# Scatter of edge aggregates in four turns: semaphores, the per-turn counts that the node update waits for, and how those counts are made

A Trainium2 kernel in raw Bass, reviewed for correctness before it was run.

## The reference

~~~python
import numpy as np
import jax
import jax.numpy as jnp
def _softmax(x, axis=-1):
    return jax.nn.softmax(x, axis=axis)
def _gelu(x):
    return jax.nn.gelu(x, approximate=True)
def _silu(x):
    return jax.nn.silu(x)
def _sigmoid(x):
    return jax.nn.sigmoid(x)
def _layernorm(x, axis=-1, eps=1e-05):
    m = jnp.mean(x, axis=axis, keepdims=True)
    v = jnp.var(x, axis=axis, keepdims=True)
    return (x - m) / jnp.sqrt(v + eps)
def _scatter_add(tgt, idx, src, axis=0):
    return tgt.at[idx].add(src)
def _segment_sum(src, seg, n):
    return jax.ops.segment_sum(src, seg, n)
kernel_name = 'mk_gnn_resnorm_d2_gnn_r32_a7576c'
def setup_inputs(seed: int=0):
    np.random.seed(seed)
    _w = jnp.asarray
    def _rec_inputs():
        import jax
        import jax.numpy as jnp
        _gk = jax.random.key(seed)
        x = -0.0001006 + 1 * jax.random.normal(jax.random.fold_in(_gk, 1), (50000, 96), jnp.float32)
        src = jax.random.randint(jax.random.fold_in(_gk, 2), (25000,), 0, 50000, jnp.int32)
        dst = jax.random.randint(jax.random.fold_in(_gk, 3), (25000,), 0, 50000, jnp.int32)
        _o = jnp.argsort(dst, stable=True)
        src = src[_o]
        dst = dst[_o]
        edge_attr_32 = 0.000196303 + 1.00016 * jax.random.normal(jax.random.fold_in(_gk, 11), (25000, 32), jnp.float32)
        edge_attr_96 = 5.93493e-05 + 1.00006 * jax.random.normal(jax.random.fold_in(_gk, 12), (25000, 96), jnp.float32)
        return (x, src, dst, edge_attr_32, edge_attr_96)
    x, src, dst, edge_attr_32, edge_attr_96 = _rec_inputs()
    def _L0_gnn_setup():
        import jax, jax.numpy as jnp
        import numpy as np
        N, E = (50000, 25000)
        ND, ED = (96, 32)
        def _gelu(x):
            return jax.nn.gelu(x, approximate=False)
        key = jax.random.key(seed)
        ks = jax.random.split(key, 16)
        s = lambda fan_in: 1.0 / np.sqrt(fan_in)
        inp = {'x': jax.random.normal(ks[0], (N, ND), jnp.float32), 'edge_index': jax.random.randint(ks[1], (2, E), 0, N, jnp.int32), 'edge_attr': jax.random.normal(ks[2], (E, ED), jnp.float32), 'mW1': jax.random.uniform(ks[3], (ND + ED, ND), jnp.float32, -s(ND + ED), s(ND + ED)), 'mb1': jnp.zeros((ND,), jnp.float32), 'mW2': jax.random.uniform(ks[4], (ND, ND), jnp.float32, -s(ND), s(ND)), 'mb2': jnp.zeros((ND,), jnp.float32), 'gW1': jax.random.uniform(ks[5], (ND + ED, ND), jnp.float32, -s(ND + ED), s(ND + ED)), 'gb1': jnp.zeros((ND,), jnp.float32), 'gW2': jax.random.uniform(ks[6], (ND, 1), jnp.float32, -s(ND), s(ND)), 'gb2': jnp.zeros((1,), jnp.float32), 'uW1': jax.random.uniform(ks[7], (2 * ND, ND), jnp.float32, -s(2 * ND), s(2 * ND)), 'ub1': jnp.zeros((ND,), jnp.float32), 'uW2': jax.random.uniform(ks[8], (ND, ND), jnp.float32, -s(ND), s(ND)), 'ub2': jnp.zeros((ND,), jnp.float32), 'ln_g': jnp.ones((ND,), jnp.float32), 'ln_b': jnp.zeros((ND,), jnp.float32)}
        return inp
    _L0_gnn_all = _L0_gnn_setup()
    _L0_gnn_in = {k: v for k, v in _L0_gnn_all.items() if k in ('mW1', 'mb1', 'mW2', 'mb2', 'gW1', 'gb1', 'gW2', 'gb2', 'uW1', 'ub1', 'uW2', 'ub2', 'ln_g', 'ln_b')}
    del _L0_gnn_all
    def _L1_gnn_setup():
        import jax, jax.numpy as jnp
        import numpy as np
        N_NODES = 50000
        N_EDGES = 25000
        IN_DIM = 96
        NUM_HEADS = 8
        HEAD_DIM = IN_DIM // NUM_HEADS
        key = jax.random.key(seed)
        ks = jax.random.split(key, 11)
        s = 1.0 / np.sqrt(IN_DIM)
        return {'x': jax.random.normal(ks[0], (N_NODES, IN_DIM), dtype=jnp.float32), 'edge_index': jax.random.randint(ks[1], (2, N_EDGES), 0, N_NODES, dtype=jnp.int64), 'edge_attr': jax.random.normal(ks[2], (N_EDGES, IN_DIM), dtype=jnp.float32), 'Wq': jax.random.normal(ks[3], (IN_DIM, IN_DIM), dtype=jnp.float32) * s, 'bq': jax.random.normal(ks[4], (IN_DIM,), dtype=jnp.float32) * s, 'Wk': jax.random.normal(ks[5], (IN_DIM, IN_DIM), dtype=jnp.float32) * s, 'bk': jax.random.normal(ks[6], (IN_DIM,), dtype=jnp.float32) * s, 'We': jax.random.normal(ks[7], (IN_DIM, IN_DIM), dtype=jnp.float32) * s, 'be': jax.random.normal(ks[8], (IN_DIM,), dtype=jnp.float32) * s, 'Wv': jax.random.normal(ks[9], (IN_DIM, IN_DIM), dtype=jnp.float32) * s, 'bv': jax.random.normal(ks[10], (IN_DIM,), dtype=jnp.float32) * s}
    _L1_gnn_all = _L1_gnn_setup()
    _L1_gnn_in = {k: v for k, v in _L1_gnn_all.items() if k in ('Wq', 'bq', 'Wk', 'bk', 'We', 'be', 'Wv', 'bv')}
    del _L1_gnn_all
    return {'x': x, 'src': src, 'dst': dst, 'edge_attr_32': edge_attr_32, 'edge_attr_96': edge_attr_96, 'L0_gnn_mW1': _L0_gnn_in['mW1'], 'L0_gnn_mb1': _L0_gnn_in['mb1'], 'L0_gnn_mW2': _L0_gnn_in['mW2'], 'L0_gnn_mb2': _L0_gnn_in['mb2'], 'L0_gnn_gW1': _L0_gnn_in['gW1'], 'L0_gnn_gb1': _L0_gnn_in['gb1'], 'L0_gnn_gW2': _L0_gnn_in['gW2'], 'L0_gnn_gb2': _L0_gnn_in['gb2'], 'L0_gnn_uW1': _L0_gnn_in['uW1'], 'L0_gnn_ub1': _L0_gnn_in['ub1'], 'L0_gnn_uW2': _L0_gnn_in['uW2'], 'L0_gnn_ub2': _L0_gnn_in['ub2'], 'L0_gnn_ln_g': _L0_gnn_in['ln_g'], 'L0_gnn_ln_b': _L0_gnn_in['ln_b'], 'L1_gnn_Wq': _L1_gnn_in['Wq'], 'L1_gnn_bq': _L1_gnn_in['bq'], 'L1_gnn_Wk': _L1_gnn_in['Wk'], 'L1_gnn_bk': _L1_gnn_in['bk'], 'L1_gnn_We': _L1_gnn_in['We'], 'L1_gnn_be': _L1_gnn_in['be'], 'L1_gnn_Wv': _L1_gnn_in['Wv'], 'L1_gnn_bv': _L1_gnn_in['bv']}
def reference(x, src, dst, edge_attr_32, edge_attr_96, L0_gnn_mW1, L0_gnn_mb1, L0_gnn_mW2, L0_gnn_mb2, L0_gnn_gW1, L0_gnn_gb1, L0_gnn_gW2, L0_gnn_gb2, L0_gnn_uW1, L0_gnn_ub1, L0_gnn_uW2, L0_gnn_ub2, L0_gnn_ln_g, L0_gnn_ln_b, L1_gnn_Wq, L1_gnn_bq, L1_gnn_Wk, L1_gnn_bk, L1_gnn_We, L1_gnn_be, L1_gnn_Wv, L1_gnn_bv):
    import jax
    import jax.numpy as jnp
    def _L0_gnn_ref(x, edge_index, edge_attr, mW1, mb1, mW2, mb2, gW1, gb1, gW2, gb2, uW1, ub1, uW2, ub2, ln_g, ln_b):
        import jax, jax.numpy as jnp
        import numpy as np
        N, E = (50000, 25000)
        ND, ED = (96, 32)
        def _gelu(x):
            return jax.nn.gelu(x, approximate=False)
        src, dst = (edge_index[0], edge_index[1])
        edge_input = jnp.concatenate([x[src], edge_attr], axis=-1)
        messages = _gelu(edge_input @ mW1 + mb1) @ mW2 + mb2
        gates = jax.nn.sigmoid(_gelu(edge_input @ gW1 + gb1) @ gW2 + gb2)
        aggregated = jax.ops.segment_sum(messages * gates, dst, num_segments=x.shape[0])
        combined = jnp.concatenate([x, aggregated], axis=-1)
        update = _gelu(combined @ uW1 + ub1) @ uW2 + ub2
        h = x + update
        mu = jnp.mean(h, axis=-1, keepdims=True)
        var = jnp.mean(jnp.square(h - mu), axis=-1, keepdims=True)
        return (h - mu) * jax.lax.rsqrt(var + 1e-05) * ln_g + ln_b
    def _L1_gnn_ref(x, edge_index, edge_attr, Wq, bq, Wk, bk, We, be, Wv, bv):
        import jax, jax.numpy as jnp
        import numpy as np
        N_NODES = 50000
        N_EDGES = 25000
        IN_DIM = 96
        NUM_HEADS = 8
        HEAD_DIM = IN_DIM // NUM_HEADS
        N = x.shape[0]
        H, D = (NUM_HEADS, HEAD_DIM)
        Q_h = (x @ Wq + bq).reshape(N, H, D)
        K_h = (x @ Wk + bk).reshape(N, H, D)
        V_h = (x @ Wv + bv).reshape(N, H, D)
        E = (edge_attr @ We + be).reshape(-1, H, D)
        src_idx = edge_index[0]
        dst_idx = edge_index[1]
        src = K_h[src_idx]
        dest = Q_h[dst_idx]
        score = src * dest / jnp.sqrt(jnp.asarray(D, x.dtype))
        score = score * E
        score = jnp.exp(jnp.clip(score.sum(-1, keepdims=True), -5.0, 5.0))
        msg = V_h[src_idx] * score
        wV = jax.ops.segment_sum(msg, dst_idx, num_segments=N)
        Z = jax.ops.segment_sum(score, dst_idx, num_segments=N)
        h_out = wV / (Z + 1e-06)
        return h_out.reshape(N, H * D)
    edge_index = jnp.stack([src, dst])
    x = _layernorm(x + _L0_gnn_ref(x, edge_index, edge_attr_32, L0_gnn_mW1, L0_gnn_mb1, L0_gnn_mW2, L0_gnn_mb2, L0_gnn_gW1, L0_gnn_gb1, L0_gnn_gW2, L0_gnn_gb2, L0_gnn_uW1, L0_gnn_ub1, L0_gnn_uW2, L0_gnn_ub2, L0_gnn_ln_g, L0_gnn_ln_b), axis=-1)
    x = _layernorm(x + _L1_gnn_ref(x, edge_index, edge_attr_96, L1_gnn_Wq, L1_gnn_bq, L1_gnn_Wk, L1_gnn_bk, L1_gnn_We, L1_gnn_be, L1_gnn_Wv, L1_gnn_bv), axis=-1)
    return x
_drawn_inputs = setup_inputs
def setup_inputs(seed=0):
    import zlib
    import numpy as np
    out = dict(_drawn_inputs(seed))
    spreads = {'L0_gnn_mb1': (0.0, 2.0),
     'L0_gnn_mb2': (0.0, 2.0),
     'L0_gnn_gb1': (0.0, 2.0),
     'L0_gnn_ub1': (0.0, 0.439),
     'L0_gnn_ub2': (0.0, 0.1),
     'L0_gnn_ln_g': (1.0, 0.2),
     'L0_gnn_ln_b': (0.0, 0.1)}
    factors = {'edge_attr_32': 8.0,
     'L0_gnn_mW1': 8.0,
     'L0_gnn_mW2': 8.0,
     'L0_gnn_gW1': 8.0,
     'L0_gnn_gW2': 8.0,
     'L1_gnn_bq': 6.228,
     'L1_gnn_bk': 6.401,
     'L1_gnn_be': 5.57}
    for name, (base, spread) in spreads.items():
        noise = np.random.default_rng([zlib.crc32(name.encode()), seed]).standard_normal(out[name].shape)
        drawn = base * np.exp(spread * noise) if base else spread * noise
        out[name] = jnp.asarray(drawn.astype(out[name].dtype))
    for name, factor in factors.items():
        out[name] = (out[name] * factor).astype(out[name].dtype)
    return out
~~~

## The kernel before

This version passed the check below.

Parts that the change does not touch are left out, as marked.

~~~python
from contextlib import ExitStack
import numpy as np
import concourse.bass as bass
from concourse import mybir
P = 128
N, E, D, DE = 50000, 25000, 96, 32
HEADS = 8
HD = D // HEADS
DH = D + HEADS
EJ = 4
EROWS = P * EJ
EGROUPS = -(-E // EROWS)
EFULL = EGROUPS - 1
ETAIL = E - EFULL * EROWS
ETAIL_J, ETAIL_P = ETAIL // P, ETAIL % P
ETILES = EGROUPS * EJ
TQ = 96
TFULL, TTAIL = E // P, E % P
NJ = 8
NROWS = P * NJ
NGROUPS = -(-N // NROWS)
ZJ = 10
ZSTEPS = -(-N // (P * ZJ))
XSLOTS = 4
AHEAD = 24
EDGE_LEAD, LEAD, LEAD_LATER, BEHIND = 8, 4, 2, 7
EA_FROM = (0, 1, 5, 16, 27, 38, EGROUPS)
NEEDS = 4
GTURNS = 4
FAR = 1 << 20
BANK = 512
MAGIC = 0x5F3759DF
EPS = 1e-5
F32 = mybir.dt.float32
I32 = mybir.dt.int32
ALU = mybir.AluOpType
ACT = mybir.ActivationFunctionType
assert TTAIL == ZSTEPS
assert EGROUPS == NGROUPS and 2 * TQ < TFULL < ETILES and ETAIL_P
assert BEHIND > LEAD and AHEAD > LEAD
def per_slot(i, slots=2):
    return 16 * (i // slots + 1)
def of_group(g, turns=2):
    return 16 * EJ * (g // turns + 1)
def build(nc, x, src, dst, ea32, ea96, mW1, mb1, mW2, mb2, gW1, gb1, gW2, gb2, uW1, ub1, uW2, ub2,
          ln_g, ln_b, Wq, bq, Wk, bk, We, be, Wv, bv, ident_c, heads_c, spare_c, bounds_c, out):
    with ExitStack() as ctx:
        def sb(name, shape, dt=F32):
            return ctx.enter_context(nc.sbuf_tensor(name, shape, dt))
        def sem(name):
            return ctx.enter_context(nc.semaphore(name))
        agg_d = nc.dram_tensor("agg_d", [ZSTEPS * P * ZJ, D], F32).ap()
        x1_d = agg_d[0:N, :]
        cont_d = nc.dram_tensor("cont_d", [1, EGROUPS * EROWS + EJ], F32).ap()
        ident = sb("ident", [P, P])
        heads = sb("heads", [D, DH])
        mW1s, gW1s = sb("mW1s", [P, D]), sb("gW1s", [P, D])
        mW2s, gW2c, gW2s = sb("mW2s", [D + 1, D]), sb("gW2c", [D, 1]), sb("gW2s", [D, D])
        uW1x, uW1a, uW2s = sb("uW1x", [D, D]), sb("uW1a", [D, D]), sb("uW2s", [D + 1, D])
        mW2T, mU = sb("mW2T", [D, D + 1]), sb("mU", [D + 1, D])
        centre = sb("centre", [D, D])
        uW2m = sb("uW2m", [D + 1, 2])
        Wqs, Wks, Wes, Wvs = sb("Wqs", [D, D]), sb("Wks", [D, D]), sb("Wes", [D, D]), sb("Wvs", [D, DH])
        mb1s, gb1s, gb2s, ub1s = (sb(n, [D, 1]) for n in ("mb1s", "gb1s", "gb2s", "ub1s"))
        bqs, bks, bes, bvs = sb("bqs", [D, 1]), sb("bks", [D, 1]), sb("bes", [D, 1]), sb("bvs", [DH, 1])
        lng, lnb = sb("lng", [P, D]), sb("lnb", [P, D])
        zeros = sb("zeros", [P, ZJ * D])
        src_i = sb("src_i", [P, EGROUPS, EJ], I32)
        group_dst = sb("group_dst", [1, EGROUPS + 1])
        starts_ends = sb("starts_ends", [1, 2, NGROUPS])
        ones, beside = sb("ones", [NGROUPS, NGROUPS]), sb("beside", [NGROUPS, 2])
        reached = sb("reached", [NGROUPS, 2, EGROUPS])
        bounds = sb("bounds", [1, 2, NGROUPS], I32)
        pairs = sb("pairs", [1, 2, 2, EGROUPS], I32)
        need = sb("need", [1, 2, 2, EGROUPS], I32)
        need_agg, need_x1 = need[:, :, 0, :], need[:, :, 1, :]
        put_at = sb("put_at", [P, EGROUPS, EJ], I32)
        spare, spare_f = sb("spare", [P, EGROUPS, EJ], I32), sb("spare_f", [P, EGROUPS, EJ])
        dst_at = sb("dst_at", [P, EGROUPS, EJ], I32)
        wide = sb("wide", [P, EGROUPS * EJ, D + DE])
        rows = wide[:, :, 0:D]
        x_in = sb("x_in", [P, XSLOTS, NJ * D])
        tile_rows = x_in[0:TQ, :, :].rearrange("q s f -> q (s f)").rearrange("q (n h p) -> q n h p", h=3, p=P)
        src_r, dst_r, next_r = (tile_rows[:, n].bitcast(I32) for n in range(3))
        src_f, dst_f, same_f, put_f = (tile_rows[:, n] for n in range(3, 7))
        nT = sb("nT", [D + 1, 2, NJ * P])
        node_work = sb("node_work", [P, 6, 2, NJ * D])
        hg, xb, y, agg_in, x1o, oo = (node_work[:, k, :, :] for k in range(6))
        bn = sb("bn", [P, 2, NJ, 6])
        mean, mdif, sqs, nv = (sb(n, [P, k, NJ]) for n, k in (("mean", 1), ("mdif", 2), ("sqs", 2), ("nv", 3)))
        nvar, nroot, nhalf = sb("nvar", [P, 3, NJ]), sb("nroot", [P, 3, NJ]), sb("nhalf", [P, 3, NJ])
        nscale, nshift = sb("nscale", [P, 2, 3, NJ]), sb("nshift", [P, 2, NJ])
        einT = sb("einT", [P, 2, EROWS])
        xT = einT[0:D, :, :]
# ... lines 95 to 110 left out
        ps = ctx.enter_context(nc.psum_tensor("ps", [P, 8, BANK], F32))
        spread_ends, spread_next, spread_cols = ps[0:NGROUPS, 4, 0:NGROUPS], ps[0:EGROUPS, 4, 64:64 + EGROUPS], ps[0:NGROUPS, 4, 128:130]
        counts = ps[0:1, 4, 192:192 + 2 * EGROUPS].rearrange("a (k g) -> a k g", k=2)
        def two_banks(b):
            return ps[:, b:b + 2, 0:EJ * D]
# ... lines 116 to 119 left out
        edge_weights_loaded = sem("edge_weights_loaded")
        weights_loaded, index_loaded = sem("weights_loaded"), sem("index_loaded")
        first_loaded, src_loaded, ident_loaded = sem("first_loaded"), sem("src_loaded"), sem("ident_loaded")
        group_loaded = sem("group_loaded")
        src_cast, src_turned, src_made = sem("src_cast"), sem("src_turned"), sem("src_made")
        dst_cast, put_cast, dst_turned = sem("dst_cast"), sem("put_cast"), sem("dst_turned")
        centre_step = sem("centre_step")
        index_made, same_made, cont_stored = sem("index_made"), sem("same_made"), sem("cont_stored")
        needs_step, needs_made, spread, counted = sem("needs_step"), sem("needs_made"), sem("spread"), sem("counted")
        weights_made, zeros_stored = sem("weights_made"), sem("zeros_stored")
        xs_gathered = [sem(f"xs_gathered{t}") for t in range(GTURNS)]
        ea32_loaded = [sem(f"ea32_loaded{k}") for k in range(len(EA_FROM) - 1)]
        ein_turned, einT_copied = sem("ein_turned"), sem("einT_copied")
        hidden_summed, gelu_done = sem("hidden_summed"), sem("gelu_done")
        message_summed, gate_summed = sem("message_summed"), sem("gate_summed")
        tanh_done, gated = sem("tanh_done"), sem("gated")
        mask_loaded = [sem("mask_loaded0"), sem("mask_loaded1")]
        scanned, agg_summed, agg_copied = sem("scanned"), sem("agg_summed"), sem("agg_copied")
        agg_added = [sem("agg_added0"), sem("agg_added1")]
        agg_loaded = [sem("agg_loaded0"), sem("agg_loaded1")]
        x_loaded = [sem(f"x_loaded{s}") for s in range(XSLOTS)]
        x_turned, xT_copied, node_summed = sem("x_turned"), sem("xT_copied"), sem("node_summed")
        x_centred = sem("x_centred")
        node_gelu, update_summed = sem("node_gelu"), sem("update_summed")
        hg_made, xb_made, y_made = sem("hg_made"), sem("xb_made"), sem("y_made")
        stats_step, root_step, norms_ready = sem("stats_step"), sem("root_step"), sem("norms_ready")
        h_measured, y_measured = sem("h_measured"), sem("y_measured")
        x1_made, out_made = sem("x1_made"), sem("out_made")
        x1_stored = [sem("x1_stored0"), sem("x1_stored1")]
        out_stored = [sem("out_stored0"), sem("out_stored1")]
        xd_gathered = [sem(f"xd_gathered{t}") for t in range(3)]
        x1s_gathered = [sem(f"x1s_gathered{t}") for t in range(GTURNS)]
        ea_loaded = [sem("ea_loaded0"), sem("ea_loaded1")]
        cmask_loaded = [sem("cmask_loaded0"), sem("cmask_loaded1")]
        ops_turned, opsT_copied = sem("ops_turned"), sem("opsT_copied")
        k_summed, q_summed, e_summed, v_summed = (sem(n) for n in ("k_summed", "q_summed", "e_summed", "v_summed"))
        k_biased, kq_made, kqe_made = sem("k_biased"), sem("kq_made"), sem("kqe_made")
# ... lines 157 to 162 left out
        spare_loaded, spare_cast = sem("spare_loaded"), sem("spare_cast")
        out_scattered = [sem(f"out_scattered{t}") for t in range(GTURNS)]
        edge_weights = [(mW1s[:], mW1), (gW1s[:], gW1), (mW2s[0:D, :], mW2), (gW2c[:], gW2), (uW1a[:], uW1[D:2 * D, :])]
        edge_biases = [(mb1s, mb1), (gb1s, gb1)]
        weights = [(heads, heads_c), (uW1x, uW1[0:D, :]), (Wqs, Wq), (Wks, Wk), (Wes, We)]
        biases = [(ub1s, ub1), (bqs, bq), (bks, bk), (bes, be)]
        EDGE_WEIGHTS = 16 * (len(edge_weights) + len(edge_biases) + 2)
        WEIGHTS = 16 * (len(weights) + len(biases) + 6)
        def slot_total(slot):
            return 16 * len(range(slot, NGROUPS, 2))
        def node_rows(t, g):
# ... lines 174 to 177 left out
        def _(sp):
            def tile_load(to, of, base, landed):
                sp.dma_start(to[:, 1, :], of[base + TQ * P:base + 2 * TQ * P].rearrange("(q p) -> q p", p=P)).then_inc(landed, 16)
                sp.dma_start(to[0:TFULL - 2 * TQ, 2, :], of[base + 2 * TQ * P:base + TFULL * P].rearrange("(q p) -> q p", p=P)).then_inc(landed, 16)
                sp.dma_start(to[TFULL - 2 * TQ:TFULL - 2 * TQ + 1, 2, 0:TTAIL - base], of[base + TFULL * P:E].rearrange("(a p) -> a p", a=1)).then_inc(landed, 16)
            for j in range(EJ):
                sp.dma_start(src_i[:, 0, j:j + 1], src[j * P:(j + 1) * P].rearrange("(p a) -> p a", a=1)).then_inc(group_loaded, 16)
# ... lines 185 to 206 left out
            for g in range(EGROUPS):
# ... lines 208 to 210 left out
                if g < ZSTEPS:
                    sp.dma_start(agg_d[g * P * ZJ:(g + 1) * P * ZJ, :].rearrange("(p j) f -> p (j f)", j=ZJ), zeros[:]).then_inc(zeros_stored, 16)
                if 2 <= g < len(EA_FROM) - 1:
                    edge_attributes(g)
            sp.wait_ge(needs_made, 2)
            def update_step(i):
                s = i % 2
                if 5 <= i < NGROUPS + 5:
                    sp.wait_ge(x1_made, i - 4)
                    if i == NGROUPS + 4:
                        sp.wait_ge(x1_stored[s], slot_total(s))
                    sp.dma_start(node_rows(x1_d, i - 5), x1o[:, 1 - s, :]).then_inc(x1_stored[1 - s], 16)
                if 0 <= i + 3 < NGROUPS:
                    if i >= 1:
                        sp.wait_ge(xb_made, i)
                    sp.dma_start(x_in[:, (i + 3) % XSLOTS, :], node_rows(x, i + 3)).then_inc(x_loaded[(i + 3) % XSLOTS], 16)
                if 0 <= i + 2 < NGROUPS:
                    if i >= 0:
                        sp.wait_ge(node_summed, i + 1)
                    landed = [sp.value_load(need_agg[0:1, t, i + 2:i + 3], min_val=16 * EJ, max_val=EJ * slot_total(0)) for t in range(2)]
                    for t in range(2):
                        sp.wait_ge(agg_added[t], landed[t])
                    if i == -2:
                        sp.wait_ge(zeros_stored, 16 * ZSTEPS)
                    sp.dma_start(agg_in[:, s, :], node_rows(agg_d, i + 2)).then_inc(agg_loaded[s], 16)
                if i >= 6:
                    sp.wait_ge(out_made, i - 5)
                    if i == NGROUPS + 5:
                        sp.wait_ge(out_stored[1 - s], slot_total(1 - s))
                    sp.dma_start(node_rows(out, i - 6), oo[:, s, :]).then_inc(out_stored[s], 16)
            for i in range(-3, NGROUPS + 6):
                update_step(i)
            for g in range(EGROUPS):
                s = g % 2
                if g >= 2:
                    sp.wait_ge(ops_turned, (g - 1) * 3)
                if g == EFULL:
                    sp.dma_start(ea[:, s, 0:ETAIL_J, :], ea96[EFULL * EROWS:TFULL * P, :].rearrange("(j p) f -> p j f", p=P)).then_inc(ea_loaded[s], 16)
                    sp.dma_start(ea[0:ETAIL_P, s, ETAIL_J, :], ea96[TFULL * P:E, :]).then_inc(ea_loaded[s], 16)
# ... lines 250 to 253 left out
                sp.dma_start(mask[:, s, :], cont_d[:, g * EROWS:(g + 1) * EROWS].broadcast_to([DH, EROWS])).then_inc(cmask_loaded[s], 16)
            for t in range(GTURNS):
                sp.wait_ge(out_scattered[t], of_group(EGROUPS - 1 - (EGROUPS - 1 - t) % GTURNS, GTURNS))
        @block.gpsimd
        def _(pool):
            def rows_at(index, g, j):
                return bass.IndirectOffsetOnAxis(ap=index[:, g, j:j + 1], axis=0)
            for g in range(EGROUPS):
                if g == 0:
                    pool.wait_ge(group_loaded, 16 * EJ)
                if g == 1:
                    pool.wait_ge(src_made, 1)
                if g == TQ // EJ:
                    pool.wait_ge(src_made, 2)
                if g >= GTURNS:
                    pool.wait_ge(xs_gathered[g % GTURNS], of_group(g - GTURNS, GTURNS))
                if g >= EDGE_LEAD:
                    pool.wait_ge(einT_copied, g - EDGE_LEAD + 1)
                for j in range(EJ):
                    pool.indirect_dma_start(rows[:, g * EJ + j, :], None, x, rows_at(src_i, g, j)).then_inc(xs_gathered[g % GTURNS], 16)
            pool.wait_ge(index_made, 2)
            pool.wait_ge(zeros_stored, 16 * ZSTEPS)
            for g in range(EGROUPS):
                pool.wait_ge(agg_copied, g + 1)
                if g >= 2:
                    pool.wait_ge(agg_added[g % 2], of_group(g - 2))
                for j in range(EJ):
                    pool.indirect_dma_start(agg_d, rows_at(put_at, g, j), rows[:, g * EJ + j, :], None).then_inc(agg_added[g % 2], 16)
            def needs_from(g):
                ahead_of = min(NEEDS, EGROUPS - g)
                _, values = nc.values_load_multi_w_load_instructions(need_x1[0:1, :, g:g + ahead_of], engines=[mybir.EngineType.Pool], min_val=16, max_val=slot_total(0))
                return [values[k::ahead_of] for k in range(ahead_of)]
            pool.wait_ge(needs_made, 2)
            needs = needs_from(0)
            for g in range(EGROUPS):
                pool.wait_ge(agg_added[g % 2], of_group(g))
                if g >= 3:
                    pool.wait_ge(xd_gathered[g % 3], of_group(g - 3, 3))
                for s in range(2):
                    pool.wait_ge(x1_stored[s], needs[g % NEEDS][s])
                for j in range(EJ):
                    pool.indirect_dma_start(rows[:, g * EJ + j, :], None, x1_d, rows_at(dst_at, g, j)).then_inc(xd_gathered[g % 3], 16)
                    if j == 0 and (g + 1) % NEEDS == 0 and g + 1 < EGROUPS:
                        needs = needs_from(g + 1)
            for s in range(2):
                pool.wait_ge(x1_stored[s], slot_total(s))
            def gather_src(g):
                if g >= GTURNS:
                    pool.wait_ge(x1s_gathered[g % GTURNS], of_group(g - GTURNS, GTURNS))
                lead = LEAD if g < 2 * BEHIND else LEAD_LATER
                if g >= lead:
                    pool.wait_ge(ops_turned, 3 * (g - lead) + 1)
                for j in range(EJ):
                    pool.indirect_dma_start(ahead[:, g % AHEAD, j, :], None, x1_d, rows_at(src_i, g, j)).then_inc(x1s_gathered[g % GTURNS], 16)
            def scatter_out(g):
                if g >= GTURNS:
                    pool.wait_ge(out_scattered[g % GTURNS], of_group(g - GTURNS, GTURNS))
                pool.wait_ge(fin_made, g + 1)
                for j in range(EJ):
                    pool.indirect_dma_start(out, rows_at(put_at, g, j), rows[:, g * EJ + j, :], None,
                                            bounds_check=N - 1, oob_is_err=False).then_inc(out_scattered[g % GTURNS], 16)
            for g in range(EGROUPS + BEHIND):
                if g < EGROUPS:
                    gather_src(g)
                if g == BEHIND:
                    for s in range(2):
                        pool.wait_ge(out_stored[s], slot_total(s))
                if g >= BEHIND:
                    scatter_out(g - BEHIND)
            for t in range(GTURNS):
                pool.wait_ge(out_scattered[t], of_group(EGROUPS - 1 - (EGROUPS - 1 - t) % GTURNS, GTURNS))
        @block.tensor
        def _(pe):
# ... lines 327 to 343 left out
            turn_tiles(ps[:, 5, 0:ETILES], put_f, (0, 1, 2), dst_turned)
            pe.wait_ge(needs_step, 4)
            pe.matmul(spread_ends, ones[0:1, :], starts_ends[0:1, 0, :], start=True, stop=True)
            pe.matmul(spread_next, ones[0:1, :], group_dst[0:1, 1:], start=True, stop=True)
            pe.matmul(spread_cols[:, 0:1], group_dst[0:1, 0:EGROUPS], ident[0:1, 0:1], start=True, stop=True)
            pe.matmul(spread_cols[:, 1:2], starts_ends[0:1, 1, :], ident[0:1, 0:1], start=True, stop=True).then_inc(spread, 1)
            pe.wait_ge(needs_step, 7)
            pe.matmul(counts.rearrange("a k g -> a (k g)"), ones[:, 0:1], reached[:, :, :].rearrange("p k g -> p (k g)"), start=True, stop=True).then_inc(counted, 1)
            pe.wait_ge(edge_weights_loaded, EDGE_WEIGHTS)
            pe.wait_ge(weights_made, 4)
# ... lines 354 to 357 left out
            def edge_step(i):
                s = i % 2
                if 0 <= i < EGROUPS:
                    pe.wait_ge(einT_copied, i + 1)
                    pe.matmul(ps[0:D, 2, :], mW1s[:, :], einT[:, s, :], start=True, stop=True).then_inc(hidden_summed, 1)
                    pe.matmul(ps[0:D, 3, :], gW1s[:, :], einT[:, s, :], start=True, stop=True).then_inc(hidden_summed, 1)
                if i + 1 < EGROUPS:
                    pe.wait_ge(xs_gathered[(i + 1) % GTURNS], of_group(i + 1, GTURNS))
                    if i + 1 in EA_FROM:
                        k = EA_FROM.index(i + 1)
                        pe.wait_ge(ea32_loaded[k], 16 if EA_FROM[k + 1] < EGROUPS else 32)
                    for j in range(EJ):
                        turn(ps[:, 1 - s, j * P:(j + 1) * P], wide[:, (i + 1) * EJ + j, :], ein_turned if j == EJ - 1 else None)
                if 0 <= i < EGROUPS:
                    pe.wait_ge(gelu_done, i * 2 + 1)
                    if i >= 1:
                        pe.wait_ge(scanned, i)
                    if i == 0:
                        pe.wait_ge(needs_step, 9)
                    pe.matmul(ps[0:D, 4, :], mU[:, :], gm1[:, :], start=True, stop=True).then_inc(message_summed, 1)
                    pe.wait_ge(gelu_done, i * 2 + 2)
                    if i == 0:
                        pe.wait_ge(index_made, 2)
                        pe.wait_ge(src_made, 2)
                    pe.matmul(ps[0:D, 5, :], gW2s[:, :], gg[:, :], start=True, stop=True).then_inc(gate_summed, 1)
                if i >= 1:
                    pe.wait_ge(scanned, i)
                    for j in range(EJ):
                        m = pe.transpose(ps[:, 6 + (1 - s), j * D:(j + 1) * D], seg[0:D, 1 - s, j * P:(j + 1) * P], ident[0:D, 0:D])
                    m.then_inc(agg_summed, 1)
            for i in range(-1, EGROUPS + 1):
                edge_step(i)
            pe.wait_ge(weights_loaded, WEIGHTS)
            pe.wait_ge(weights_made, 7)
            pe.wait_ge(einT_copied, EGROUPS)
            pe.wait_ge(gelu_done, 2 * EGROUPS)
            pe.wait_ge(scanned, EGROUPS)
# ... lines 395 to 433 left out
            def attend_step(i):
# ... lines 435 to 451 left out
                if i + 1 < EGROUPS:
                    n = i + 1
                    pe.wait_ge(x1s_gathered[n % GTURNS], of_group(n, GTURNS))
                    for j in range(EJ):
                        turn(ps[0:D, 0, j * P:(j + 1) * P], ahead[:, n % AHEAD, j, :], ops_turned if j == EJ - 1 else None)
                    sum_heads(i)
                    pe.wait_ge(xd_gathered[n % 3], of_group(n, 3))
                    for j in range(EJ):
                        turn(ps[0:D, 1, j * P:(j + 1) * P], rows[:, n * EJ + j, :], ops_turned if j == EJ - 1 else None)
# ... lines 461 to 468 left out
        def _(act):
# ... lines 470 to 540 left out
            def attend_step(i):
# ... lines 542 to 545 left out
                if i >= 3:
                    act.wait_ge(cnorm_ready, i - 2)
                    for j in range(EJ):
                        o = act.activation(rows[:, (i - 3) * EJ + j, :], yc[:, 1 - s, j, :], ACT.Identity,
                                           bias=cshift[:, 1 - s, j:j + 1], scale=cscale[:, 1 - s, j:j + 1])
                    o.then_inc(fin_made, 1)
# ... lines 552 to 558 left out
            for t in range(2):
                act.wait_ge(x1_stored[t], slot_total(t))
            for i in range(-1, EGROUPS + 3):
                attend_step(i)
        @block.vector
        def _(dve):
# ... lines 565 to 570 left out
            dve.memset(bvs[:, :], 1.0).then_inc(pads_set, 1)
            dve.memset(ones[:, :], 1.0).then_inc(needs_step, 1)
            dve.memset(group_dst[:, EGROUPS:], float(FAR)).then_inc(needs_step, 1)
            flat = lambda t: t[:, :, :].rearrange("p g j -> p (g j)")
            dve.wait_ge(first_loaded, 16)
# ... lines 576 to 587 left out
            dve.wait_ge(dst_cast, 1)
            dve.scalar_tensor_tensor(put_f, same_f, float(FAR), dst_f, ALU.mult, ALU.add).then_inc(put_cast, 1)
            dve.wait_ge(src_turned, 2)
            dve.tensor_copy(flat(src_i)[:, TQ:ETILES], ps[:, 7, TQ:ETILES]).then_inc(src_made, 1)
            dve.wait_ge(dst_turned, 1)
            dve.tensor_scalar(flat(dst_at), ps[:, 6, 0:ETILES], float(N - 1), None, ALU.min).then_inc(index_made, 1)
            dve.tensor_copy(group_dst[:, 0:EGROUPS], ps[0:1, 6, 0:ETILES].rearrange("a (g j) -> a g j", j=EJ)[:, :, 0]).then_inc(needs_step, 1)
            dve.tensor_copy(starts_ends[:, :, :], bounds[:, :, :]).then_inc(needs_step, 1)
            dve.wait_ge(dst_turned, 2)
            dve.wait_ge(spare_loaded, 16)
            dve.tensor_copy(spare_f[:, :, :], spare[:, :, :]).then_inc(spare_cast, 1)
            dve.wait_ge(spare_cast, 1)
            dve.tensor_tensor(flat(put_at), ps[:, 5, 0:ETILES], flat(spare_f), ALU.min).then_inc(index_made, 1)
            dve.wait_ge(spread, 1)
            dve.tensor_copy(beside[:, :], spread_cols).then_inc(needs_step, 1)
            dve.wait_ge(needs_step, 5)
            dve.tensor_scalar(reached[:, 0, :], spread_ends, beside[:, 0:1], None, ALU.is_gt).then_inc(needs_step, 1)
            dve.tensor_scalar(reached[:, 1, :], spread_next, beside[:, 1:2], None, ALU.is_ge).then_inc(needs_step, 1)
            dve.wait_ge(counted, 1)
            dve.tensor_scalar(pairs[:, 0, :, :], counts, 2.0, 1.0, ALU.max, ALU.add).then_inc(needs_step, 1)
            dve.tensor_scalar(pairs[:, 1, :, :], counts, 2.0, None, ALU.max).then_inc(needs_step, 1)
            dve.wait_ge(needs_step, 9)
            dve.tensor_scalar(pairs[:], pairs[:], 1, None, ALU.arith_shift_right).then_inc(needs_step, 1)
            dve.wait_ge(needs_step, 10)
            dve.tensor_scalar(need_agg, pairs[:, :, 0, :], 16 * EJ, None, ALU.mult).then_inc(needs_made, 1)
            dve.tensor_scalar(need_x1, pairs[:, :, 1, :], 16, None, ALU.mult).then_inc(needs_made, 1)
            dve.wait_ge(pads_set, 7)
            dve.wait_ge(edge_weights_loaded, EDGE_WEIGHTS)
            dve.tensor_scalar(gW2s[:, :], zeros[0:D, 0:D], gW2c[:, 0:1], None, ALU.add).then_inc(weights_made, 1)
            dve.tensor_scalar(mW2s[:, :], mW2s[:, :], 0.5, None, ALU.mult).then_inc(weights_made, 1)
            dve.tensor_scalar(gb2s[:, :], gb2s[:, :], 0.5, None, ALU.mult).then_inc(weights_made, 1)
            def centre_update():
                dve.wait_ge(weights_loaded, WEIGHTS)
                dve.tensor_scalar(centre[:, :], ident[0:D, 0:D], -1.0 / D, None, ALU.add).then_inc(weights_made, 1)
                dve.tensor_reduce(uW2m[:, 0:1], uW2s[:, :], mybir.AxisListType.X, ALU.add).then_inc(centre_step, 1)
                dve.wait_ge(centre_step, 1)
                dve.tensor_scalar(uW2m[:, 1:2], uW2m[:, 0:1], 1.0 / D, None, ALU.mult).then_inc(centre_step, 1)
                dve.wait_ge(centre_step, 2)
                dve.tensor_scalar(uW2s[:, :], uW2s[:, :], uW2m[:, 1:2], None, ALU.subtract).then_inc(weights_made, 1)
            dve.wait_ge(weights_made, 5)
            dve.wait_ge(folded, 1)
            dve.tensor_copy(mW2T[:, :], ps[0:D, 3, 0:D + 1]).then_inc(folded, 1)
            dve.wait_ge(folded, 3)
            dve.tensor_copy(mU[:, :], ps[0:D + 1, 2, 0:D]).then_inc(folded, 1)
            def edge_step(i):
                s = i % 2
                if i < EGROUPS:
                    dve.wait_ge(tanh_done, i + 1)
                    dve.scalar_tensor_tensor(ps[0:D, 4, :], gate[:, :], 1.0, ps[0:D, 4, :], ALU.add, ALU.mult).then_inc(gated, 1)
                    dve.wait_ge(gated, i + 1)
                    dve.wait_ge(mask_loaded[s], per_slot(i))
                    before = seg[0:D, 1 - s, EROWS - 1:EROWS] if i >= 1 else 0.0
                    dve.tensor_tensor_scan(seg[0:D, s, :], mask[0:D, s, :], ps[0:D, 4, :], before, ALU.mult, ALU.add).then_inc(scanned, 1)
                if i >= 1:
                    dve.wait_ge(agg_summed, i)
                    dve.tensor_copy(rows[:, (i - 1) * EJ:i * EJ, :],
                                    ps[:, 6 + (1 - s), 0:EJ * D].rearrange("p (j f) -> p j f", j=EJ)).then_inc(agg_copied, 1)
                if i == 3:
# ... lines 646 to 655 left out
            def norm_op(k, apart, squares, var, with_eps, guess, half, done, base, root=None):
                gi, vi = guess.bitcast(I32), with_eps.bitcast(I32)
                dve.wait_ge(done, base + k)
                if k == 0:
                    ins = dve.scalar_tensor_tensor(apart, apart, 0.25, apart, ALU.mult, ALU.mult)
                elif k == 1:
                    ins = dve.scalar_tensor_tensor(var[0], squares, 1.0 / D, apart, ALU.mult, ALU.add)
                elif k == 2:
                    ins = dve.tensor_scalar(with_eps, var[1], EPS, None, ALU.add)
                elif k == 3:
                    ins = dve.tensor_scalar(gi, vi, 1, None, ALU.arith_shift_right)
                elif k == 4:
                    ins = dve.tensor_scalar(gi, gi, -1, MAGIC, ALU.mult, ALU.add)
                elif k % 3 == 2:
                    ins = dve.scalar_tensor_tensor(half, guess, -0.5, guess, ALU.mult, ALU.mult)
                elif k % 3 == 0:
                    ins = dve.tensor_tensor(half, half, with_eps, ALU.mult)
# ... lines 673 to 678 left out
            NORM_OPS = 14
            NSTEPS = NORM_OPS + 5
# ... lines 681 to 683 left out
            def update_step(i):
# ... lines 685 to 721 left out
                if i < NGROUPS:
                    if with_y:
                        dve.wait_ge(y_made, i - 1)
                    dve.tensor_tensor(rows_of(xb, s), x_in[:, i % XSLOTS, :].rearrange("p (j f) -> p j f", j=NJ), lnbb[s], ALU.add).then_inc(xb_made, 1)
                    dve.tensor_tensor(halves(hg), two_banks(4 + 2 * s).rearrange("p b (j f) -> p b j f", f=D), lng4, ALU.mult).then_inc(hg_made, 1)
                if not draining:
                    norm(NJ + 2)
                done = root_base(i) + NORM_OPS
                def scales(k):
                    if k == 0:
                        dve.wait_ge(root_step, done)
                        dve.scalar_tensor_tensor(nshift[:, s, :], mean[:, 0, :], -1.0, nscale[:, s, 1, :], ALU.mult, ALU.mult).then_inc(norms_ready, 1)
                        dve.tensor_tensor(nv[:, 2, :], nv[:, 1, :], nscale[:, s, 1, :], ALU.mult).then_inc(root_step, 1)
                    else:
                        dve.wait_ge(root_step, done + 1)
                        dve.tensor_tensor(nv[:, 2, :], nv[:, 2, :], nscale[:, s, 1, :], ALU.mult).then_inc(root_step, 1)
                if with_y:
                    dve.wait_ge(y_made, i - 1)
# ... lines 740 to 756 left out
                dve.tensor_tensor(mdif[:, :, :], bn[:, :, :, 1], bn[:, :, :, 4], ALU.subtract).then_inc(root_step, 1)
                dve.tensor_tensor(sqs[:, :, :], bn[:, :, :, 2], bn[:, :, :, 5], ALU.add).then_inc(root_step, 1)
                dve.wait_ge(root_step, done + 3)
                dve.scalar_tensor_tensor(mean[:, 0, :], mdif[:, 1, :], -0.5, bn[:, 1, :, 1], ALU.mult, ALU.add).then_inc(root_step, 1)
            for i in range(NGROUPS + 4):
                update_step(i)
            def attend_step(i):
# ... lines 764 to 771 left out
                if with_edges:
                    dve.wait_ge(q_summed, i + 1)
                    dve.wait_ge(k_biased, i + 1)
                    dve.scalar_tensor_tensor(kq[:, :], ps[0:D, 4, :], bqs[:, 0:1], kS[:, :], ALU.add, ALU.mult).then_inc(kq_made, 1)
                if with_norm:
                    dve.wait_ge(cstats_step, i - 1)
                    if i >= 3:
                        dve.wait_ge(cnorm_ready, i - 2)
                    dve.tensor_tensor(csum[:, :], cbn[:, :, 1], cbn[:, :, 4], ALU.add).then_inc(croot_step, 1)
                    dve.tensor_tensor(cdif[:, :], cbn[:, :, 1], cbn[:, :, 4], ALU.subtract).then_inc(croot_step, 1)
                    dve.tensor_tensor(csqs[:, :], cbn[:, :, 2], cbn[:, :, 5], ALU.add).then_inc(croot_step, 1)
                if with_edges:
                    dve.wait_ge(e_summed, i + 1)
                    dve.wait_ge(kq_made, i + 1)
                    dve.scalar_tensor_tensor(kqe[:, :], ps[0:D, 5, :], bes[:, 0:1], kq[:, :], ALU.add, ALU.mult).then_inc(kqe_made, 1)
                norm(0)
                if with_mean:
                    dve.wait_ge(seg_turned, i)
                    back = ps[:, 7, 0:EJ * DH].rearrange("p (j f) -> p j f", j=EJ)
                    dve.tensor_scalar(zr[:, 0, :, :], back[:, :, D:DH], 1e-6, None, ALU.add).then_inc(z_step, 1)
                norm(1)
                if with_mean:
# ... lines 794 to 805 left out
                if with_edges:
                    dve.wait_ge(heads_summed, i + 1)
                    dve.tensor_scalar(clip[:, :], ps[0:DH, 5, :], -5.0, 5.0, ALU.max, ALU.min).then_inc(clipped, 1)
                norm(7)
                if with_mean:
                    dve.wait_ge(hc_made, i)
                    if i >= 3:
                        dve.wait_ge(fin_made, i - 2)
                    dve.tensor_tensor(yc[:, 1 - s, :, :], back[:, :, 0:D], rows[:, (i - 1) * EJ:i * EJ, :], ALU.add).then_inc(yc_made, 1)
                norm(8)
                for j in range(EJ):
# ... lines 817 to 822 left out
                if with_edges:
                    dve.wait_ge(score_made, i + 1)
                    dve.scalar_tensor_tensor(ps[0:DH, 6, :], ps[0:DH, 6, :], bvs[:, 0:1], score[:, :], ALU.add, ALU.mult).then_inc(weighed, 1)
                norm(13)
                if with_edges:
                    dve.wait_ge(weighed, i + 1)
                    dve.wait_ge(cmask_loaded[s], per_slot(i))
                    before = seg[:, 1 - s, EROWS - 1:EROWS] if i >= 1 else 0.0
                    dve.tensor_tensor_scan(seg[:, s, :], mask[:, s, :], ps[0:DH, 6, :], before, ALU.mult, ALU.add).then_inc(cscanned, 1)
                if with_norm:
                    if i >= 4:
# ... lines 834 to 836 left out
                    dve.wait_ge(croot_step, i * 18 - 18)
                    dve.scalar_tensor_tensor(cshift[:, s, :], csum[:, :], -0.5, croot[:, :], ALU.mult, ALU.mult).then_inc(cnorm_ready, 1)
            for i in range(0, EGROUPS + 2):
                attend_step(i)
_ORDER = ["x", "src", "dst", "edge_attr_32", "edge_attr_96"] + [
# ... lines 842 to 853 left out
def kernel(**inputs):
# ... lines 855 to 858 left out
    args = [nc.dram_tensor(n, a.shape, mybir.dt.from_np(a.dtype), kind="ExternalInput").ap() for n, a in arrays.items()]
    out = nc.dram_tensor("out", [N, D], F32, kind="ExternalOutput").ap()
# ... lines 861 to 863 left out
~~~

## The change

The scatter of summed edge messages into `agg_d` moves from two alternating semaphores to `GTURNS` (four), so the Pool queue may hold four edge groups in flight instead of two. The node update therefore needs, for each node group, four landing counts instead of two. The Vector engine makes them as `(max(c, 4) + 3 - t) >> 2` times 64, and SP loads the four values with one multi-value load. `need_x1` keeps its two-way form in a smaller buffer of its own.

~~~diff
--- before.py
+++ after.py
@@ -36,9 +36,9 @@
 ALU = mybir.AluOpType
 ACT = mybir.ActivationFunctionType
 assert TTAIL == ZSTEPS
 assert EGROUPS == NGROUPS and 2 * TQ < TFULL < ETILES and ETAIL_P
-assert BEHIND > LEAD and AHEAD > LEAD
+assert BEHIND > LEAD and AHEAD > LEAD and GTURNS == 4
 def per_slot(i, slots=2):
     return 16 * (i // slots + 1)
 def of_group(g, turns=2):
     return 16 * EJ * (g // turns + 1)
@@ -70,11 +70,10 @@
         starts_ends = sb("starts_ends", [1, 2, NGROUPS])
         ones, beside = sb("ones", [NGROUPS, NGROUPS]), sb("beside", [NGROUPS, 2])
         reached = sb("reached", [NGROUPS, 2, EGROUPS])
         bounds = sb("bounds", [1, 2, NGROUPS], I32)
-        pairs = sb("pairs", [1, 2, 2, EGROUPS], I32)
-        need = sb("need", [1, 2, 2, EGROUPS], I32)
-        need_agg, need_x1 = need[:, :, 0, :], need[:, :, 1, :]
+        need_agg = sb("need_agg", [1, GTURNS, EGROUPS], I32)
+        pairs, need_x1 = sb("pairs", [1, 2, EGROUPS], I32), sb("need_x1", [1, 2, EGROUPS], I32)
         put_at = sb("put_at", [P, EGROUPS, EJ], I32)
         spare, spare_f = sb("spare", [P, EGROUPS, EJ], I32), sb("spare_f", [P, EGROUPS, EJ])
         dst_at = sb("dst_at", [P, EGROUPS, EJ], I32)
         wide = sb("wide", [P, EGROUPS * EJ, D + DE])
@@ -134,9 +133,9 @@
         message_summed, gate_summed = sem("message_summed"), sem("gate_summed")
         tanh_done, gated = sem("tanh_done"), sem("gated")
         mask_loaded = [sem("mask_loaded0"), sem("mask_loaded1")]
         scanned, agg_summed, agg_copied = sem("scanned"), sem("agg_summed"), sem("agg_copied")
-        agg_added = [sem("agg_added0"), sem("agg_added1")]
+        agg_added = [sem(f"agg_added{t}") for t in range(GTURNS)]
         agg_loaded = [sem("agg_loaded0"), sem("agg_loaded1")]
         x_loaded = [sem(f"x_loaded{s}") for s in range(XSLOTS)]
         x_turned, xT_copied, node_summed = sem("x_turned"), sem("xT_copied"), sem("node_summed")
         x_centred = sem("x_centred")
@@ -226,10 +225,10 @@
                     sp.dma_start(x_in[:, (i + 3) % XSLOTS, :], node_rows(x, i + 3)).then_inc(x_loaded[(i + 3) % XSLOTS], 16)
                 if 0 <= i + 2 < NGROUPS:
                     if i >= 0:
                         sp.wait_ge(node_summed, i + 1)
-                    landed = [sp.value_load(need_agg[0:1, t, i + 2:i + 3], min_val=16 * EJ, max_val=EJ * slot_total(0)) for t in range(2)]
-                    for t in range(2):
+                    _, landed = nc.values_load_multi_w_load_instructions(need_agg[0:1, :, i + 2], engines=[mybir.EngineType.SP], min_val=16 * EJ, max_val=EJ * slot_total(0))
+                    for t in range(GTURNS):
                         sp.wait_ge(agg_added[t], landed[t])
                     if i == -2:
                         sp.wait_ge(zeros_stored, 16 * ZSTEPS)
                     sp.dma_start(agg_in[:, s, :], node_rows(agg_d, i + 2)).then_inc(agg_loaded[s], 16)
@@ -274,20 +273,20 @@
             pool.wait_ge(index_made, 2)
             pool.wait_ge(zeros_stored, 16 * ZSTEPS)
             for g in range(EGROUPS):
                 pool.wait_ge(agg_copied, g + 1)
-                if g >= 2:
-                    pool.wait_ge(agg_added[g % 2], of_group(g - 2))
+                if g >= GTURNS:
+                    pool.wait_ge(agg_added[g % GTURNS], of_group(g - GTURNS, GTURNS))
                 for j in range(EJ):
-                    pool.indirect_dma_start(agg_d, rows_at(put_at, g, j), rows[:, g * EJ + j, :], None).then_inc(agg_added[g % 2], 16)
+                    pool.indirect_dma_start(agg_d, rows_at(put_at, g, j), rows[:, g * EJ + j, :], None).then_inc(agg_added[g % GTURNS], 16)
             def needs_from(g):
                 ahead_of = min(NEEDS, EGROUPS - g)
                 _, values = nc.values_load_multi_w_load_instructions(need_x1[0:1, :, g:g + ahead_of], engines=[mybir.EngineType.Pool], min_val=16, max_val=slot_total(0))
                 return [values[k::ahead_of] for k in range(ahead_of)]
             pool.wait_ge(needs_made, 2)
             needs = needs_from(0)
             for g in range(EGROUPS):
-                pool.wait_ge(agg_added[g % 2], of_group(g))
+                pool.wait_ge(agg_added[g % GTURNS], of_group(g, GTURNS))
                 if g >= 3:
                     pool.wait_ge(xd_gathered[g % 3], of_group(g - 3, 3))
                 for s in range(2):
                     pool.wait_ge(x1_stored[s], needs[g % NEEDS][s])
@@ -372,9 +371,9 @@
                     pe.wait_ge(gelu_done, i * 2 + 1)
                     if i >= 1:
                         pe.wait_ge(scanned, i)
                     if i == 0:
-                        pe.wait_ge(needs_step, 9)
+                        pe.wait_ge(needs_step, 13)
                     pe.matmul(ps[0:D, 4, :], mU[:, :], gm1[:, :], start=True, stop=True).then_inc(message_summed, 1)
                     pe.wait_ge(gelu_done, i * 2 + 2)
                     if i == 0:
                         pe.wait_ge(index_made, 2)
@@ -603,15 +602,18 @@
             dve.wait_ge(needs_step, 5)
             dve.tensor_scalar(reached[:, 0, :], spread_ends, beside[:, 0:1], None, ALU.is_gt).then_inc(needs_step, 1)
             dve.tensor_scalar(reached[:, 1, :], spread_next, beside[:, 1:2], None, ALU.is_ge).then_inc(needs_step, 1)
             dve.wait_ge(counted, 1)
-            dve.tensor_scalar(pairs[:, 0, :, :], counts, 2.0, 1.0, ALU.max, ALU.add).then_inc(needs_step, 1)
-            dve.tensor_scalar(pairs[:, 1, :, :], counts, 2.0, None, ALU.max).then_inc(needs_step, 1)
-            dve.wait_ge(needs_step, 9)
+            for t in range(GTURNS):
+                dve.tensor_scalar(need_agg[:, t, :], counts[:, 0, :], float(GTURNS), float(GTURNS - 1 - t), ALU.max, ALU.add).then_inc(needs_step, 1)
+            dve.tensor_scalar(pairs[:, 0, :], counts[:, 1, :], 2.0, 1.0, ALU.max, ALU.add).then_inc(needs_step, 1)
+            dve.tensor_scalar(pairs[:, 1, :], counts[:, 1, :], 2.0, None, ALU.max).then_inc(needs_step, 1)
+            dve.wait_ge(needs_step, 13)
+            dve.tensor_scalar(need_agg[:], need_agg[:], 2, None, ALU.arith_shift_right).then_inc(needs_step, 1)
             dve.tensor_scalar(pairs[:], pairs[:], 1, None, ALU.arith_shift_right).then_inc(needs_step, 1)
-            dve.wait_ge(needs_step, 10)
-            dve.tensor_scalar(need_agg, pairs[:, :, 0, :], 16 * EJ, None, ALU.mult).then_inc(needs_made, 1)
-            dve.tensor_scalar(need_x1, pairs[:, :, 1, :], 16, None, ALU.mult).then_inc(needs_made, 1)
+            dve.wait_ge(needs_step, 15)
+            dve.tensor_scalar(need_agg[:], need_agg[:], 16 * EJ, None, ALU.mult).then_inc(needs_made, 1)
+            dve.tensor_scalar(need_x1[:], pairs[:], 16, None, ALU.mult).then_inc(needs_made, 1)
             dve.wait_ge(pads_set, 7)
             dve.wait_ge(edge_weights_loaded, EDGE_WEIGHTS)
             dve.tensor_scalar(gW2s[:, :], zeros[0:D, 0:D], gW2c[:, 0:1], None, ALU.add).then_inc(weights_made, 1)
             dve.tensor_scalar(mW2s[:, :], mW2s[:, :], 0.5, None, ALU.mult).then_inc(weights_made, 1)
~~~

## The check

The check is the build for the chip, then a run in the instruction-level simulator with its race detector on. The run must end, and the outputs must be finite and agree with the reference within bounds. The ways it can end:

A. it passes
B. a data race: two accesses to the same memory (SBUF, PSUM or DRAM) that nothing orders, a PSUM bank conflict among them
C. a semaphore race: a wait that different increments can meet, or an increment or clear that is not ordered with a wait and can change what the wait sees
D. deadlock or hang: instructions wait on each other for ever, whether the build finds the cycle, the simulator stops, or the run times out
E. NaN or inf turns up in an output or on the way
F. wrong values: finite, but they differ from the reference by more than the check allows
G. a read of memory that was never written or still holds another tile's data, or an access out of bounds
H. the build refuses the kernel: no space, an operand or instruction that the hardware rules do not allow, or a check of the builder such as low-precision accumulation
I. the chip stops the program with an error

## The review, before the run

**Count arithmetic.** `counts[:, 0, :]` holds c, the number of edge groups that start below a node group's end. Turn t must have landed ceil((c - t)/4) groups, which is `(c + 3 - t) >> 2`. The code adds `float(GTURNS - 1 - t)`, shifts by 2 and multiplies by 64.
- At c = 49 this gives 13, 12, 12, 12. Turn 0 really gets 13 groups (0, 4, ..., 48), or 832 increments.
- The clamp to 4 gives at least 64 on every turn, which meets `min_val=16 * EJ`. The maximum of 832 is below 1600.
- The clamp makes early node groups wait for edge groups 0 to 3. Those scatters do not depend on any node update, so there is no cycle.

**`needs_step`.** The increments are two memsets, `group_dst`, `starts_ends`, `beside` and two `reached` (7), then four `need_agg` writes (11) and two `pairs` writes (13).
- `dve.wait_ge(needs_step, 13)` covers all the inputs of the shifts. The shifts make 15, and `wait_ge(needs_step, 15)` precedes the multiplies.
- PE now waits for 13 before it overwrites PSUM bank 4, so every read of `counts` is finished.
- `needs_made` still ends at 2, and SP and Pool wait for 2.

**Shapes and space.** `need_agg` [1,4,49], `pairs` and `need_x1` [1,2,49] together take 1568 bytes, the same as before. `need_x1[0:1, :, g:g + ahead_of]` keeps its meaning. `need_agg[0:1, :, i + 2]` is four elements at stride 49. Pool's last batch (`ahead_of` = 1) already loaded elements at a stride, 98 before the change. Only two semaphores are added.

**`agg_added`.** Group g waits for `of_group(g - GTURNS, GTURNS)` before it adds to the same semaphore, so each multiple of 64 identifies complete groups. The later gather into `rows` waits for `of_group(g, GTURNS)`, so the scatter has finished reading its source. No shown user keeps the old `% 2`.

**Real rows of `agg_d`.** Destinations are sorted, and only the last edge of a run keeps its `dst`, so real rows are written once. SP reads them after the four waits, and `x1_d` stores follow that read. Later edge groups touch only higher rows or spare rows. The zero stores are ordered by `zeros_stored`.

**Spare rows of `agg_d`, the place that deserves the least trust.** Every edge that is not the last of its run gets `dst + FAR`, and `ALU.min` with `spare_f` turns that into a spare row at or above N.
- `agg_d` has `ZSTEPS * P * ZJ` = 40 * 1280 = 51200 rows, so there are only 1200 spare rows.
- Before, groups g-1 and g could be in flight together: 1024 positions, which fit in 1200.
- After, `if g >= GTURNS` admits g-3 to g: 2048 positions over at most 1200 rows. By pigeonhole some share a row.
- The change touches neither `agg_d`'s size nor `spare_c`. If the table is N + e mod 1200, edge e meets edge e + 1200, two or three groups later.

About 25000 - 50000(1 - e^-0.5), or 5300 edges (21 %), go to spare rows. Roughly a thousand pairs would really be written twice. Nothing orders such a pair: `agg_copied` orders only the producer, and `agg_added[g % GTURNS]` now speaks of g-4. In the Trainium skill, "DMA: Bandwidth & Descriptors" states that sharing a queue or engine does not order two DMAs and that the completion semaphore does.

Pool issues all gathers from `x` before its first scatter, so many groups are ready at once and the new depth will be used.

Spare values are never read, so the outputs would stay right. The fault would be an unordered write against a write in DRAM. The final scatter to `out` also runs four deep but drops spare rows through `bounds_check=N - 1`, so its depth is no precedent. Two things are not visible: the table's contents, and whether the detector resolves indirect rows. A whole-tensor treatment would already have rejected the version before. A table sized [P, EGROUPS, EJ] rather than one value per partition suggests that distinct rows across DMAs mattered.

**Numerics.** The counts are small integers, exact in fp32, and the float path is unchanged.

Chances: A 28, B 62, C 3, D 2, E 0, F 1, G 1, H 3, I 0.

Forecast: B

## The result

The version failed with a data race.

~~~text
RaceCondition: Single-core race (core 0)
WRITE(agg_d) without proper synchronization with prior op WRITE(agg_d) that updates agg_added0 to 16, but this WRITE only waited on agg_added0 >= 0. Both are SDMA packets (numbered per (queue, engine) ring, over the whole run, in the order their producers registered them): prior is packet #196 on SWDGE queue 0 (qPoolDynamic) engine 3; current is packet #204 on SWDGE queue 0 (qPoolDynamic) engine 3: same ring (engine 3), but no packet from #196 up to (not including) #204 carries DMB or WB, and a bit on the later packet itself orders nothing before it. Remedy: DMB or WB on the earlier packet (or [cut]
Prior Instruction I-3500 :  PL DMACopy out=[dt.float32@agg_d_set:[[96, 51200], [1, 96]]] in=[dt.float32@wide_set:[[25088, 128], [1, 96]], dt.int32@put_at_set:[[196, 128], [1, 1]], R[Pool_last_index_3498]] queue=qPoolDynamic mode=Copy oob_is_err=True cce_op=AluOpType.bypass single_packet=False ant_dge_precooked=False  update:S[agg_added0]+=16
Current Instruction I-3526 :  PL DMACopy out=[dt.float32@agg_d_set:[[96, 51200], [1, 96]]] in=[dt.float32@wide_set+1024:[[25088, 128], [1, 96]], dt.int32@put_at_set+8:[[196, 128], [1, 1]], R[Pool_last_index_3524]] queue=qPoolDynamic mode=Copy oob_is_err=True cce_op=AluOpType.bypass single_packet=False ant_dge_precooked=False  update:S[agg_added2]+=16
~~~

## The repair

A later version passed the same check. Against the failing version:

~~~diff
--- before.py
+++ after.py
@@ -43,19 +43,19 @@
 def of_group(g, turns=2):
     return 16 * EJ * (g // turns + 1)
 def build(nc, x, src, dst, ea32, ea96, mW1, mb1, mW2, mb2, gW1, gb1, gW2, gb2, uW1, ub1, uW2, ub2,
           ln_g, ln_b, Wq, bq, Wk, bk, We, be, Wv, bv, ident_c, heads_c, spare_c, bounds_c, out):
     with ExitStack() as ctx:
         def sb(name, shape, dt=F32):
             return ctx.enter_context(nc.sbuf_tensor(name, shape, dt))
         def sem(name):
             return ctx.enter_context(nc.semaphore(name))
-        agg_d = nc.dram_tensor("agg_d", [ZSTEPS * P * ZJ, D], F32).ap()
+        agg_d = nc.dram_tensor("agg_d", [N + GTURNS * EROWS, D], F32).ap()
         x1_d = agg_d[0:N, :]
         cont_d = nc.dram_tensor("cont_d", [1, EGROUPS * EROWS + EJ], F32).ap()
         ident = sb("ident", [P, P])
         heads = sb("heads", [D, DH])
         mW1s, gW1s = sb("mW1s", [P, D]), sb("gW1s", [P, D])
         mW2s, gW2c, gW2s = sb("mW2s", [D + 1, D]), sb("gW2c", [D, 1]), sb("gW2s", [D, D])
         uW1x, uW1a, uW2s = sb("uW1x", [D, D]), sb("uW1a", [D, D]), sb("uW2s", [D + 1, D])
         mW2T, mU = sb("mW2T", [D, D + 1]), sb("mU", [D + 1, D])
         centre = sb("centre", [D, D])
@@ -588,20 +588,21 @@
             dve.scalar_tensor_tensor(put_f, same_f, float(FAR), dst_f, ALU.mult, ALU.add).then_inc(put_cast, 1)
             dve.wait_ge(src_turned, 2)
             dve.tensor_copy(flat(src_i)[:, TQ:ETILES], ps[:, 7, TQ:ETILES]).then_inc(src_made, 1)
             dve.wait_ge(dst_turned, 1)
             dve.tensor_scalar(flat(dst_at), ps[:, 6, 0:ETILES], float(N - 1), None, ALU.min).then_inc(index_made, 1)
             dve.tensor_copy(group_dst[:, 0:EGROUPS], ps[0:1, 6, 0:ETILES].rearrange("a (g j) -> a g j", j=EJ)[:, :, 0]).then_inc(needs_step, 1)
             dve.tensor_copy(starts_ends[:, :, :], bounds[:, :, :]).then_inc(needs_step, 1)
             dve.wait_ge(dst_turned, 2)
             dve.wait_ge(spare_loaded, 16)
-            dve.tensor_copy(spare_f[:, :, :], spare[:, :, :]).then_inc(spare_cast, 1)
-            dve.wait_ge(spare_cast, 1)
+            for t in range(GTURNS):
+                dve.tensor_scalar(spare_f[:, t::GTURNS, :], spare[:, t::GTURNS, :], t // 2 * 2 * EROWS, None, ALU.add).then_inc(spare_cast, 1)
+            dve.wait_ge(spare_cast, GTURNS)
             dve.tensor_tensor(flat(put_at), ps[:, 5, 0:ETILES], flat(spare_f), ALU.min).then_inc(index_made, 1)
             dve.wait_ge(spread, 1)
             dve.tensor_copy(beside[:, :], spread_cols).then_inc(needs_step, 1)
             dve.wait_ge(needs_step, 5)
             dve.tensor_scalar(reached[:, 0, :], spread_ends, beside[:, 0:1], None, ALU.is_gt).then_inc(needs_step, 1)
             dve.tensor_scalar(reached[:, 1, :], spread_next, beside[:, 1:2], None, ALU.is_ge).then_inc(needs_step, 1)
             dve.wait_ge(counted, 1)
             for t in range(GTURNS):
                 dve.tensor_scalar(need_agg[:, t, :], counts[:, 0, :], float(GTURNS), float(GTURNS - 1 - t), ALU.max, ALU.add).then_inc(needs_step, 1)
~~~

## Which parts matter

Each of these was run through the same check:

- only the part of the repair at lines 52 to 52 (from `agg_d = nc.dram_tensor("agg_d", [ZSTEPS * P * ZJ, D], F32).ap()`) of the failing version: failed with a data race, as before

## Why

**The fault.** The change deepens the scatter into `agg_d` from two groups in flight to four, but the spare rows that dropped edges are sent to still repeat every two groups.

An edge that is not the last of its run gets `dst + FAR` from `dve.scalar_tensor_tensor(put_f, same_f, float(FAR), dst_f, ALU.mult, ALU.add)`. The `ALU.min` with `spare_f` then turns it into a spare row at or past row N. `agg_d` has 40 * 1280 = 51200 rows, so only 1200 of them are spare, fewer than the 2048 positions of four groups.

**How the message comes about.** The prior write takes its indices from `put_at_set` with no offset and its data from `wide_set` with no offset: tile 0, so g = 0, j = 0.

The current write uses `put_at_set+8` and `wide_set+1024`. A tile of `wide` is D + DE = 128 elements, so 1024 / 128 = 8: tile 8, so g = 2, j = 0.

The packet numbers agree. Pool first issues 49 * 4 = 196 gathers, so with one packet per DMA on this ring, tile 0 is packet #196 and tile 8 is #204.

In the version before, g = 2 met `if g >= 2` and waited for `agg_added[0]` to reach `of_group(0)` = 64. In the failing version `if g >= GTURNS` is false for g = 2 and g = 3. Nothing on Pool waits for `agg_added[0]` until g = 4, hence "only waited on agg_added0 >= 0". `agg_copied` orders each scatter after the copy that makes its data, not after an earlier scatter. Both packets sit on one ring, which the tool does not accept as an order.

The real rows are not the cause. `dst` is sorted and only the last edge of a run keeps its row, so the scatter writes each real row at most once. The detector also told rows apart: the version before let groups 0 and 1 overlap on the same tensor and passed.

**The repair.** `tensor_scalar(spare_f[:, t::GTURNS, :], spare[:, t::GTURNS, :], t // 2 * 2 * EROWS, ...)` adds 0 for turns 0 and 1, and 1024 for turns 2 and 3. Groups g and g+2 now use different spare rows. The rows first repeat at g+4, which the wait on `agg_added[g % GTURNS]` orders.

`agg_d` becomes N + 4 * 512 = 52048 rows, to hold the shifted indices. `wait_ge(spare_cast, GTURNS)` follows from the four increments of the split cast.

The run with only the larger `agg_d` failed with a data race as before: room alone moves no index. The index shift is what separates the writes. The shift without the larger tensor was not run. With a table that spans two groups it would name rows up to 52047 in a tensor of 51200, and this scatter does not drop such rows: the message shows `oob_is_err=True`.

This is a cure for the disorder, not a silencing: the four groups that may overlap no longer share a row. The zero stores still cover only the first 51200 rows, which does no harm as far as the printed code shows, because nothing in it reads spare rows.

The four-way counts, the `needs_step` totals and SP's multi-value load stayed as they were in the repaired version, so they have nothing to do with the failure.

**Not settled.** The contents of `spare_c` are not printed. A period of two groups (1024 rows) is inferred from the tile distance of 8, from the repair's offset of 1024, and from the exact fit of 2048 spare rows. The end of the message is cut.

## On a chip

The overlap could occur on a chip, since the skill page on DMA says that sharing an engine or queue does not order two writes, but only what a spare row ends up holding would change. No printed line reads those rows: the later gathers use `x1_d = agg_d[0:N, :]`, and `node_rows`, whose body is not printed, also slices `out`, which has N rows. So no wrong output is expected; this was not run on a chip.

## The review in hindsight

The forecast was right, in letter and in cause. The deciding step was to set the new depth against the size of a resource that the diff leaves alone: "`if g >= GTURNS` admits g-3 to g: 2048 positions over at most 1200 rows." It then closed the other ways of ordering the pair (`agg_copied`, the new semaphore, the shared queue). It also saw that the version before could not have passed if the detector treated `agg_d` as one block.

One guess was off. "If the table is N + e mod 1200" would make tile 0 first meet tile 9. The message shows tile 0 against tile 8, a distance of 1024, which is the old in-flight depth of two groups times `EROWS`. The review marked it as conditional and the conclusion did not rest on it; its estimate of roughly a thousand pairs comes out much the same at a distance of 1024.

The remark that the outputs would stay right fits the code; no run shows it.

## What to carry to other kernels

When a change lets more DMAs be in flight, list everything that rotated with the old depth, not only the semaphores: dump rows, index tables and scratch areas may repeat with the old period. Compare the new number of positions in flight with the number of distinct targets. A larger buffer does not help until the indices that point into it change too, as the run of the size change alone showed. Rows that nobody reads still race under a detector that sees two unordered writes.
